# A change to a kernel

A Trainium2 kernel in Tile. Each change is traced through the code before it is run; then its result is given, and at the end why.

## The inputs

From the reference program:

~~~python
kernel_name = 'mk_gnn_ffn_d1_gnn_r8_b6500b'
def setup_inputs(seed: int=0):
    np.random.seed(seed)
    _w = jnp.asarray
    def _rec_inputs():
        import jax
        import jax.numpy as jnp
        _gk = jax.random.key(seed)
        x = -0.0002928 + 1 * jax.random.normal(jax.random.fold_in(_gk, 1), (2048, 256), jnp.float32)
        _s = jax.random.randint(jax.random.fold_in(_gk, 2), (32768,), 0, 2048, jnp.int32)
        _d = jax.random.randint(jax.random.fold_in(_gk, 3), (32768,), 0, 2048, jnp.int32)
        _loop = jnp.arange(2048, dtype=jnp.int32)
        src = jnp.concatenate([_s, _d, _loop])
        dst = jnp.concatenate([_d, _s, _loop])
        _o = jnp.argsort(dst, stable=True)
        src = src[_o]
        dst = dst[_o]
        edge_weight = 0.000469736 + 0.999927 * jax.random.normal(jax.random.fold_in(_gk, 12), (67584,), jnp.float32)
        node_vec1 = jax.random.uniform(jax.random.fold_in(_gk, 13), (2048, 1), jnp.float32, 0.0, 1)
        return (x, src, dst, edge_weight, node_vec1)
    x, src, dst, edge_weight, node_vec1 = _rec_inputs()
    def _L0_gnn_setup():
        import jax, jax.numpy as jnp
        import numpy as np
        IN_FEATURES = 2048
        OUT_FEATURES = 2048
        NNZ = 125000
        BATCH = 256
        key = jax.random.key(seed)
        k1, k2, k3 = jax.random.split(key, 3)
        x = jax.random.normal(k1, (IN_FEATURES, BATCH), dtype=jnp.float32)
        values = jax.random.normal(k2, (NNZ,), dtype=jnp.float32)
        indices = jax.random.randint(k3, (2, NNZ), 0, OUT_FEATURES, dtype=jnp.int64)
        bias = jnp.zeros((OUT_FEATURES, 1), dtype=jnp.float32)
        return {'x': x, 'values': values, 'indices': indices, 'bias': bias}
    _L0_gnn_all = _L0_gnn_setup()
    _L0_gnn_in = {k: v for k, v in _L0_gnn_all.items() if k in ()}
    del _L0_gnn_all
    def _L0_ffn_setup():
        import jax, jax.numpy as jnp
        import numpy as np
        TOP_K = 2
        LN_EPS = 1e-05
        key = jax.random.key(seed)
        ks = jax.random.split(key, 8)
        B, S, D, E, H = (16, 1024, 256, 8, 1024)
        x = jax.random.normal(ks[0], (B, S, D), dtype=jnp.float32)
        Wr = jax.random.normal(ks[1], (D, E), dtype=jnp.float32) * 0.1
        br = jnp.zeros((E,), dtype=jnp.float32)
        ln_g = jnp.ones((E, D), dtype=jnp.float32)
        ln_b = jnp.zeros((E, D), dtype=jnp.float32)
        W1 = jax.random.normal(ks[2], (E, D, H), dtype=jnp.float32) * (1.0 / np.sqrt(D))
        b1 = jnp.zeros((E, H), dtype=jnp.float32)
        W2 = jax.random.normal(ks[3], (E, H, D), dtype=jnp.float32) * (1.0 / np.sqrt(H))
        b2 = jnp.zeros((E, D), dtype=jnp.float32)
        return {'x': x, 'Wr': Wr, 'br': br, 'ln_g': ln_g, 'ln_b': ln_b, 'W1': W1, 'b1': b1, 'W2': W2, 'b2': b2}
    _L0_ffn_all = _L0_ffn_setup()
    _L0_ffn_in = {k: v for k, v in _L0_ffn_all.items() if k in ('Wr', 'br', 'ln_g', 'ln_b', 'W1', 'b1', 'W2', 'b2')}
    del _L0_ffn_all
    return {'x': x, 'src': src, 'dst': dst, 'edge_weight': edge_weight, 'node_vec1': node_vec1, 'L0_ffn_Wr': _L0_ffn_in['Wr'], 'L0_ffn_br': _L0_ffn_in['br'], 'L0_ffn_ln_g': _L0_ffn_in['ln_g'], 'L0_ffn_ln_b': _L0_ffn_in['ln_b'], 'L0_ffn_W1': _L0_ffn_in['W1'], 'L0_ffn_b1': _L0_ffn_in['b1'], 'L0_ffn_W2': _L0_ffn_in['W2'], 'L0_ffn_b2': _L0_ffn_in['b2']}
~~~

## The kernel

This version passes the check below. Parts that the changes do not touch are left out, as marked.

~~~python
from contextlib import ExitStack
import concourse.bass as bass
import concourse.tile as tile
from concourse import mybir
from concourse._compat import with_exitstack
from concourse.bass import ds
from concourse.masks import make_identity
F32 = mybir.dt.float32
BF16 = mybir.dt.bfloat16
F16 = mybir.dt.float16
I32 = mybir.dt.int32
AF = mybir.ActivationFunctionType
OP = mybir.AluOpType
AX = mybir.AxisListType
PSUM = bass.MemoryType.PSUM
DRAM = bass.MemoryType.DRAM
WAITS = mybir.DependencyInfo(mybir.DependencyClass.Sync, mybir.DependencyReason.DATA)
P = 128
EPS = 1e-5
@with_exitstack
def kernel_body(
    ctx: ExitStack,
    tc: tile.TileContext,
    x: bass.AP,
    src: bass.AP,
    dst: bass.AP,
    edge_weight: bass.AP,
    node_vec1: bass.AP,
    Wr: bass.AP,
    br: bass.AP,
    ln_g: bass.AP,
    ln_b: bass.AP,
    W1: bass.AP,
    b1: bass.AP,
    W2: bass.AP,
    b2: bass.AP,
    out: bass.AP,
):
    nc = tc.nc
    N, D = x.shape
    NE, _, H = W1.shape
    E = src.shape[0]
    NB = N // P
    EJ = E // P
    KD = D // P
    KH = H // P
# ... lines 47 to 57 stand in the diff
    NF = (2 * N // P + NE - 1) // TT
    NU = NF + NE
    DX = D + NE
    RW = D + 4
    AHEAD = 2
    EARLY = 3
    consts = ctx.enter_context(tc.tile_pool(name="consts", bufs=1))
    small = ctx.enter_context(tc.tile_pool(name="small", bufs=2))
    dram = ctx.enter_context(tc.tile_pool(name="dram", bufs=1, space=DRAM))
    gnn = ctx.enter_context(ExitStack())
    xpool = gnn.enter_context(tc.tile_pool(name="xpool", bufs=1))
    first_i = xpool.tile([P, 1], I32, name="first_i")
    nc.sync.dma_start(first_i, dst.rearrange("(p j) -> p j", p=P)[:, 0:1])
# ... lines 71 to 91 stand in the diff
    nc.gpsimd.iota(jp, pattern=[[1, P]], base=0, channel_multiplier=-1)
    before = consts.tile([P, P], BF16, name="before")
    nc.vector.tensor_scalar(before, jp, 0.0, None, op0=OP.is_gt)
    ones = consts.tile([P, P], F32, name="ones")
    nc.vector.memset(ones, 1.0)
    ones_b = consts.tile([P, P], BF16, name="ones_b")
    nc.vector.memset(ones_b, 1.0)
    iota_p = consts.tile([P, P], F32, name="iota_p")
    nc.gpsimd.iota(iota_p, pattern=[[1, P]], base=0, channel_multiplier=0,
                   allow_small_or_imprecise_dtypes=True)
    eps_sb = consts.tile([P, 1], F32, name="eps_sb")
    nc.vector.memset(eps_sb, EPS)
    eps2_sb = consts.tile([P, 1], F32, name="eps2_sb")
    nc.vector.memset(eps2_sb, EPS * EPS)
    tok1 = consts.tile([P, NB, 4], F16, name="tok1")
    nc.gpsimd.iota(tok1, pattern=[[P, NB], [0, 4]], base=1, channel_multiplier=1,
                   allow_small_or_imprecise_dtypes=True)
    spare_r = consts.tile([P, TT], F32, name="spare_r")
    nc.gpsimd.iota(spare_r, pattern=[[P, TT]], base=N, channel_multiplier=1,
                   allow_small_or_imprecise_dtypes=True)
    seen = consts.tile([P, NE], F32, name="seen")
    nc.gpsimd.iota(seen, pattern=[[NB, NE]], base=0, channel_multiplier=0,
                   allow_small_or_imprecise_dtypes=True)
    lists = consts.tile([P, P], F32, name="lists")
    slot_e = consts.tile([P, NU], F32, name="slot_e")
    tile_0 = consts.tile([P, TT, NU], F32, name="tile_0")
    slot_i = consts.tile([1, NU + 2], I32, name="slot_i")
    xr_d = dram.tile([N + TS, RW], F32, name="xr_d")
    y_d = dram.tile([N + TS, D], F32, name="y_d")
    cols_d = dram.tile([NE, P, KH + 2 * KD], F32, name="cols_d")
    none = consts.tile([P, RW], F32, name="none")
    nc.vector.memset(none, 0.0)
    nc.vector.memset(none[:, D:D + 2], -1.0)
    iota_b = consts.tile([P, P], BF16, name="iota_b")
# ... lines 126 to 193 stand in the diff
            nc.vector.bn_aggr(mv[:, b, :], bn[:, b, :])
    prep = pool("prep", 2)
# ... lines 196 to 233 stand in the diff
        nc.vector.tensor_tensor(r, rest, w2[:, :, i - 1, 0], OP.subtract)
        nc.scalar.copy(w2[:, :, i, :], r[:, :, None].to_broadcast([P, P, 2]))
        parts[q] = (k2, w2, r)
# ... lines 237 to 327 stand in the diff
                        get_run(q + 4)
# ... lines 329 to 432 stand in the diff
        for b in range(NB):
            nc.vector.tensor_scalar(acc[:, b, :D], acc[:, b, :D], nv_c[:, b:b + 1], None,
# ... lines 435 to 442 stand in the diff
        ) as ps_any:
            off = anyp.tile([P, NB], F32, name="off", bufs=1)
            nc.gpsimd.iota(off, pattern=[[-P, NB]], base=0, channel_multiplier=0,
                           allow_small_or_imprecise_dtypes=True)
            with tc.For_i(0, E // P, 1) as t:
                cells = []
                for name, a, dt in (("s_t", src, I32), ("d_t", dst, I32),
                                    ("w_t", edge_weight, F32)):
                    cell = anyp.tile([P, 1], dt, name=name)
                    nc.sync.dma_start(cell, by_tile(a)[ds(t, 1)].rearrange("t p o -> (t p) o"))
                    cells.append(cell)
                s_t, d_t, w_t = cells
                g = anyp.tile([P, DX], F32, name="g")
                nc.gpsimd.indirect_dma_start(
                    out=g,
                    out_offset=None,
                    in_=xn_d[:, :],
                    in_offset=bass.IndirectOffsetOnAxis(ap=d_t, axis=0),
# ... lines 461 to 463 left out
                s_b = anyp.tile([P, NB], F32, name="s_b")
                nc.vector.tensor_scalar(s_b, off, s_f, None, op0=OP.add)
                for b in range(NB):
                    hot = anyp.tile([P, P], F32, name="hot")
                    nc.vector.tensor_scalar(hot, iota_p, s_b[:, b:b + 1], w_t, op0=OP.is_equal,
                                            op1=OP.mult)
                    ps = ps_any.tile([P, DX], F32, name="ps")
                    nc.tensor.matmul(ps, hot, g, start=True, stop=True)
                    nc.vector.tensor_add(acc[:, b, :], acc[:, b, :], ps)
    right = lambda name, bufs, **k: ctx.enter_context(
        tc.tile_pool(name=name, bufs=bufs, side="right", reuse_waits="tile", **k))
# ... lines 475 to 477 left out
    ps_x = ctx.enter_context(tc.tile_pool(name="ps_x", bufs=1, side="right", space=PSUM))
    ps_r = ctx.enter_context(tc.tile_pool(name="ps_r", bufs=1, side="right", space=PSUM))
    route_s = ctx.enter_context(ExitStack())
    route = route_s.enter_context(
        tc.tile_pool(name="route", bufs=2, side="right", reuse_waits="tile"))
    def new_set(pool, i, n=TT):
        return (
            pool.tile([P, n, RW], F32, name=f"xs{i}"),
            pool.tile([P, KD, H], F32, name=f"w1_{i}"),
            pool.tile([P, KH, D], F32, name=f"w2_{i}"),
            pool.tile([P, KH + 2 * KD], F32, name=f"ec{i}"),
            pool.tile([P, D], F32, name=f"b2_{i}"),
        )
    def new_head(pool, i, n=TT):
        return (
            pool.tile([P, KD, n * P], F32, name=f"xeT{i}"),
            pool.tile([P, n], F32, name=f"wt{i}"),
            pool.tile([P, n, D], F32, name=f"b2w{i}"),
# ... lines 496 to 500 left out
    tos = [wpool.tile([P, TT], I32, name=f"to_i{i}") for i in range(AHEAD + 6)]
# ... lines 502 to 504 left out
    for i in range(EARLY + NF):
        k = i - EARLY if i - EARLY < LAST else i - EARLY + 1
        if k < NF:
            whole.append(Slot(k if i >= EARLY else i, TT, i % len(sets), i % (AHEAD + 2), i % 2,
# ... lines 509 to 512 left out
    with tc.manual_schedule(engines=ALL - {ET.Pool}):
# ... lines 514 to 517 left out
        def square(b):
            sq = route.tile([P, D], F32, name="sq")
            nc.scalar.activation(sq, acc[:, b, :D], AF.Square, bias=less_m[:, b:b + 1], scale=1.0,
                                 accum_out=squares[:, b:b + 1])
# ... lines 522 to 525 left out
        def roots(s):
            s["sd"] = sd2 = route.tile([P, 2, s["n"]], F32, name=f"sd2{s['i']}", bufs=1)
# ... lines 528 to 530 left out
        def scales(s):
            b0 = s["b"]
# ... lines 533 to 718 left out
        nc.gpsimd.iota(over, pattern=[[-N, NE]], base=P - 1, channel_multiplier=0,
                       allow_small_or_imprecise_dtypes=True)
        enough = route.tile([P, NE], F32, name="enough", bufs=1)
        nc.gpsimd.iota(enough, pattern=[[N, NE]], base=TS, channel_multiplier=0,
                       allow_small_or_imprecise_dtypes=True)
# ... lines 724 to 726 left out
        nc.gpsimd.iota(place1, pattern=[[1, TS]], base=1, channel_multiplier=0,
                       allow_small_or_imprecise_dtypes=True)
# ... lines 729 to 745 left out
        def load_slot(s):
            e = ds(offs[s.i], 1)
            tk = slotp.tile([P, TT], F32, name="tk")
            for t in range(s.n):
                pick = slotp.tile([P, P], F32, name="pick", bufs=1)
                nc.vector.scalar_tensor_tensor(pick, iota_p, tile_0[:, t, s.i:s.i + 1], lists,
                                               op0=OP.is_equal, op1=OP.mult,
                                               accum_out=tk[:, t:t + 1])
# ... lines 754 to 760 left out
        def head(s):
            xs = sets[s.set][0]
            pt = ps_x.tile([P, KD, TS], F32, name="px")
# ... lines 764 to 776 left out
        def set_weights(s):
# ... lines 778 to 783 left out
            nc.vector.tensor_mul(wr, mine, xs[:, :s.n, D + 2:D + 4])
            nc.vector.tensor_reduce(wt, wr, AX.X, OP.add)
            for t in range(s.n):
                nc.scalar.activation(b2w[:, t, :], b2r, AF.Copy, scale=wt[:, t:t + 1])
        def layer_1(s, between={}):
            xs, w1, w2, ec, b2r = sets[s.set]
            xeT = heads[s.head][0]
            hT = slotp.tile([P, KH, TS], F32, name="hT")
            for c in range(KH):
# ... lines 793 to 795 left out
                for k in range(KD):
                    nc.tensor.matmul(ph, w1[:, k, c * P:(c + 1) * P], xeT[:, k, :],
                                     start=(k == 0), stop=(k == KD - 1))
                nc.scalar.activation(hT[:, c, :s.n * P], ph, AF.Gelu, bias=ec[:, c:c + 1],
                                     scale=1.0)
            return hT
        def layer_2(s, hT, put, between={}):
            w2 = sets[s.set][2]
            xeT, wt, b2w = heads[s.head]
            for t in range(s.n):
                if t in between:
                    between[t]()
                py = ps_y.tile([P, D], F32, name="py")
                for c in range(KH):
                    nc.tensor.matmul(py, hT[:, c, t * P:(t + 1) * P], w2[:, c, :],
                                     start=(c == 0), stop=(c == KH - 1))
                ys = slotp.tile([P, D], F32, name="ys")
                nc.vector.scalar_tensor_tensor(ys, py, wt[:, t:t + 1], b2w[:, t, :], op0=OP.mult,
                                               op1=OP.add)
                put(s, t, ys)
        def put_y(s, t, ys):
            st = nc.gpsimd.indirect_dma_start(
                out=y_d[:, :],
                out_offset=bass.IndirectOffsetOnAxis(ap=tos[s.to][:, t:t + 1], axis=0),
                in_=ys,
                in_offset=None,
                compute_op=OP.add,
            )
            group = f"slot{s.early}{s.i}"
            tc.declare_no_dep(st.ins, group=group, reason="rows are unique in a slot")
            tc.add_to_no_dep_group(group, st.ins)
        def put_out(s, t, ys):
            st = nc.gpsimd.indirect_dma_start(
                out=out,
                out_offset=bass.IndirectOffsetOnAxis(ap=tos[s.to][:, t:t + 1], axis=0),
                in_=ys,
                in_offset=None,
                bounds_check=N - 1,
                oob_is_err=False,
            )
            tc.declare_no_dep(st.ins, group="last", reason="rows are unique in a slot")
            tc.add_to_no_dep_group("last", st.ins)
        def run_slot(s, nxt, *more):
            for m in more:
                load_slot(m)
            hT = layer_1(s)
            if nxt is not None:
                head(nxt)
            layer_2(s, hT, put_y)
        for u in range(EARLY):
            nc.vector.tensor_copy(sets[u][0], none[:, None, :].to_broadcast([P, TT, RW]))
            get_weights(whole[u], W1[u:u + 1], cols_d[u:u + 1], W2[u:u + 1], b2[u:u + 1])
# ... lines 848 to 860 stand in the diff
                logits(first_b)
                best(first_b, 0)
            elif p == NA // 2:
                best(first_b, 1)
                count(first_b)
                sum_counts(first_b)
                shares(first_b)
                nc.scalar.activation(warm, eps_sb, AF.Sqrt)
            elif p == NA // 2 + 1:
                choose(first_b)
        gnn.close()
        ps_h = ctx.enter_context(tc.tile_pool(name="ps_h", bufs=3, space=PSUM))
        ps_y = ctx.enter_context(tc.tile_pool(name="ps_y", bufs=2, space=PSUM))
        set_shares(first_b)
        places(first_b)
        roots(last_b)
        enlist(first_b)
        pt = choose_rows(first_b)
        scale_rows(whole[0], pt)
# ... lines 880 to 887 left out
        nc.scalar.activation(warm, eps_sb, AF.Gelu)
# ... lines 889 to 897 left out
        nc.vector.tensor_tensor(lists, listed[:, 1, :], lists_0, OP.add)
        _, offs = nc.values_load_multi_w_load_instructions(
            slot_i[0:1, :NU], engines=[mybir.EngineType.SP], min_val=0, max_val=NE - 1,
            skip_runtime_bounds_check_because="a count of at most NE - 1 ends",
# ... lines 902 to 907 left out
        more_w = ctx.enter_context(tc.tile_pool(name="more_w", bufs=1, reuse_waits="tile"))
        sets += [new_set(more_w, 3), new_set(more_w, 4, 1)]
        heads += [new_head(more_w, 2), new_head(more_w, 3, 1), new_head(more_w, 4, 1)]
        y_rows = more_w.tile([P, TT, D], F32, name="y_rows")
# ... lines 912 to 916 left out
    _, (n_whole, n_half) = nc.values_load_multi_w_load_instructions(
        slot_i[0:1, NU:NU + 2], min_val=0, max_val=NF,
        skip_runtime_bounds_check_because="the sums of the experts' slots",
    )
    at = lambda ss, i: ss[i] if i < len(ss) else None
    with ExitStack() as nest:
        for u in range(SURE - 1, len(whole)):
            s = whole[u]
            nest.enter_context(tc.If(n_whole > s.i))
# ... lines 926 to 943 left out
def kernel(**inputs):
# ... lines 945 to 949 left out
    for name in _INS:
        a = np.ascontiguousarray(inputs[name])
        arrays[f"in_{name}"] = a
        args.append(nc.dram_tensor(f"in_{name}", a.shape, mybir.dt.from_np(a.dtype),
                                   kind="ExternalInput").ap())
    args.append(nc.dram_tensor("out_0", (2048, 256), F32, kind="ExternalOutput").ap())
# ... lines 956 to 959 left out
~~~

## The check

Each version is built for the chip and then run in the instruction-level simulator with its race detector on. The run must end, and the outputs must be finite and agree with the reference within bounds. A version can fail by a data race, a semaphore race, a deadlock, NaN or inf, wrong values, a read of memory that it has not written, or a refusal by the build. The simulator fills memory that was never written with NaN and refuses most reads of bytes that still belong to an earlier tile. Tile gives a tile its slot at its first write; tiles of one tag take their slots in the order in which the code first writes them, while other ready work may be reordered; a deadlock over slots is found when the kernel is built.

## Change 1, to the kernel above

~~~diff
--- before.py
+++ after.py
@@ -47,11 +47,13 @@
     GC = 2
     NG = N // GC
     GQ = NG // P
-    RK = NB * GC
-    GB = P // GC
-    GH = GB // 2
-    QP = P // RK
-    CB = 4
+    KW = P // GC
+    LO = 64
+    HI = N // LO
+    GH = P // 4
+    GM = GH // 4
+    RUN = EJ + P
+    GROUPS = (1, 1, 2, 2, 2, 2, 2, 2, 2)
     TS = 256
     TT = TS // P
     SURE = (2 * N // P - NE) // TT
@@ -71,21 +73,26 @@
     acc = consts.tile([P, NB, DX], F32, name="acc")
     xv = x.rearrange("(b p) d -> p b d", p=P)
     xn_sb = xpool.tile([P, NB, DX], F32, name="xn_sb")
+    wr_sb = consts.tile([P, KD, NE], F32, name="wr_sb")
+    nc.scalar.dma_start(wr_sb, Wr.rearrange("(k p) e -> p k e", p=P))
+    nv_rows = small.tile([NB, P], F32, name="nv_rows", bufs=1)
+    nc.scalar.dma_start(nv_rows, node_vec1.rearrange("(b p) o -> b (p o)", p=P))
     for q in range(4):
         s = slice(q * NB // 4, (q + 1) * NB // 4)
         (nc.sync, nc.scalar)[q % 2].dma_start(acc[:, s, :D], xv[:, s, :])
-    nv_rows = small.tile([NB, P], F32, name="nv_rows", bufs=1)
-    nc.sync.dma_start(nv_rows, node_vec1.rearrange("(b p) o -> b (p o)", p=P))
     b1_rows = small.tile([NE * KH, P], F32, name="b1_rows", bufs=1)
     nc.sync.dma_start(b1_rows, b1.rearrange("e (c p) -> (e c) p", p=P))
     g_rows = small.tile([NE * KD, P], F32, name="g_rows", bufs=1)
     nc.sync.dma_start(g_rows, ln_g.rearrange("e (k p) -> (e k) p", p=P))
     be_rows = small.tile([NE * KD, P], F32, name="be_rows", bufs=1)
     nc.sync.dma_start(be_rows, ln_b.rearrange("e (k p) -> (e k) p", p=P))
-    wr_sb = consts.tile([P, KD, NE], F32, name="wr_sb")
-    nc.scalar.dma_start(wr_sb, Wr.rearrange("(k p) e -> p k e", p=P))
     br_sb = consts.tile([P, NE], F32, name="br_sb")
     nc.scalar.dma_start(br_sb, bass.AP(tensor=br.tensor, offset=br.offset, ap=[[0, P], [1, NE]]))
+    rows_d = xpool.tile([P, EJ + 1], I32, name="rows_d")
+    nc.vector.memset(rows_d[:, EJ:], N)
+    flat = lambda n: bass.AP(tensor=dst.tensor, offset=dst.offset, ap=[[EJ, P - 1], [1, n]])
+    nc.sync.dma_start(rows_d[:P - 1, :], flat(EJ + 1))
+    nc.sync.dma_start(rows_d[P - 1:, :EJ], dst.rearrange("(p j) -> p j", p=P)[P - 1:, :])
     ident = consts.tile([P, P], F32, name="ident")
     make_identity(nc, ident)
     jp = consts.tile([P, P], I32, name="jp")
@@ -126,68 +133,96 @@
     nc.vector.tensor_copy(iota_b, iota_p)
     iota_h = consts.tile([P, P], F16, name="iota_h")
     nc.vector.tensor_copy(iota_h, iota_p)
+    iota_1 = consts.tile([P, HI], BF16, name="iota_1")
+    nc.vector.tensor_scalar(iota_1, iota_p[:, :HI], 1.0, None, op0=OP.add)
+    mid_k = consts.tile([P, KW], F32, name="mid_k")
+    nc.vector.tensor_scalar(mid_k, iota_p[:, :KW], 0.5, None, op0=OP.add)
+    firsts = consts.tile([P, P], F32, name="firsts")
+    nc.gpsimd.iota(firsts, pattern=[[P, 2], [GH // 2, 2], [GH, 4], [GC, GM]], base=0,
+                   channel_multiplier=0, allow_small_or_imprecise_dtypes=True)
+    col_q = consts.tile([P, GQ], F32, name="col_q")
+    nc.gpsimd.iota(col_q, pattern=[[GC * P, GQ]], base=0, channel_multiplier=0,
+                   allow_small_or_imprecise_dtypes=True)
+    own_p = consts.tile([P, P], F32, name="own_p")
+    col_p = consts.tile([P, 1], F32, name="col_p")
+    nc.vector.scalar_tensor_tensor(own_p, firsts, 1.0, ident, op0=OP.mult, op1=OP.mult,
+                                   accum_out=col_p)
     col0 = consts.tile([P, GQ], F32, name="col0")
-    nc.gpsimd.iota(col0, pattern=[[GC * P, GQ]], base=0, channel_multiplier=GC,
-                   allow_small_or_imprecise_dtypes=True)
-    col16 = consts.tile([P, GQ], F32, name="col16")
-    nc.vector.tensor_scalar(col16, col0, -float(NB), None, op0=OP.mult)
-    colm = consts.tile([P, GQ], F32, name="colm")
-    nc.vector.tensor_scalar(colm, col0, -1.0, -0.5, op0=OP.mult, op1=OP.add)
-    colp = consts.tile([P, GQ], F32, name="colp")
-    nc.vector.tensor_scalar(colp, col0, 1.0, -0.5, op0=OP.mult, op1=OP.add)
-    c15 = consts.tile([P, 1], F32, name="c15")
-    nc.vector.memset(c15, 1.5)
-    cols_1 = gnn.enter_context(tc.tile_pool(name="cols_1", bufs=CB))
-    ps_s = gnn.enter_context(tc.tile_pool(name="ps_s", bufs=2, space=PSUM))
+    nc.vector.tensor_scalar(col0, col_q, col_p, None, op0=OP.add)
+    edge = consts.tile([P, GQ, 3], F32, name="edge")
+    nc.vector.tensor_tensor(edge, col0[:, :, None].to_broadcast([P, GQ, 3]),
+                            iota_p[:, None, :3].to_broadcast([P, GQ, 3]), OP.add)
+    nc.vector.tensor_scalar(edge, edge, -0.5, None, op0=OP.add)
+    cols_1 = gnn.enter_context(tc.tile_pool(name="cols_1", bufs=GROUPS[-1]))
+    ps_s = gnn.enter_context(tc.tile_pool(name="ps_s", bufs=3, space=PSUM))
     edges = gnn.enter_context(ExitStack())
-    cols_0 = edges.enter_context(tc.tile_pool(name="cols_0", bufs=CB))
+    cols_0 = edges.enter_context(tc.tile_pool(name="cols_0", bufs=6))
     pool = lambda name, bufs, **k: edges.enter_context(tc.tile_pool(name=name, bufs=bufs, **k))
     find = pool("find", 1)
     one_d = lambda t: t.rearrange("(e o) -> e o", o=1)
     wins = [None] * GQ
     runs = [None] * GQ
-    used_q = find.tile([P, GQ], F32, name="used_q")
-    blk = find.tile([P, GQ], F32, name="blk")
-    blk_i = find.tile([P, GQ], I32, name="blk_i")
+    used_q = find.tile([P, GQ, GC], F32, name="used_q")
+    less = find.tile([P, GQ], F32, name="less")
+    base = find.tile([P, GQ], F32, name="base")
+    base_i = find.tile([P, GQ], I32, name="base_i")
     mid = find.tile([P, GQ], F32, name="mid")
-    at = find.tile([P, GQ], F32, name="at")
-    at_i = find.tile([P, GQ], I32, name="at_i")
-    def find_blocks(pf, q0, q1):
-        less = find.tile([P, GQ, P], F32, name="less")
-        l = less[:, q0:q1, :]
-        nc.vector.tensor_tensor(l, pf[:, None, :].to_broadcast([P, q1 - q0, P]),
-                                col0[:, q0:q1, None].to_broadcast([P, q1 - q0, P]), OP.is_lt)
-        nc.vector.tensor_reduce(blk[:, q0:q1], l, AX.X, OP.add)
-        nc.vector.tensor_scalar(blk[:, q0:q1], blk[:, q0:q1], -1.0, 0.0, op0=OP.add, op1=OP.max)
-        nc.vector.tensor_copy(blk_i[:, q0:q1], blk[:, q0:q1])
-        nc.vector.tensor_scalar(mid[:, q0:q1], blk[:, q0:q1], float(EJ), EJ / 2, op0=OP.mult,
-                                op1=OP.add)
+    signs = find.tile([P, GQ, 3], F32, name="signs")
+    at = find.tile([P, GQ, 3], F32, name="at")
+    at_i = find.tile([P, GQ, GC], I32, name="at_i")
+    n_d = find.tile([P, GQ, GC], F32, name="n_d")
+    half = find.tile([P, GQ, GC], F32, name="half")
+    off = find.tile([P, GQ, GC], F32, name="off")
+    centre = find.tile([P, GQ, GC], F32, name="centre")
+    def find_run(pf, q):
+        junk = find.tile([P, P], F32, name="less_1")
+        nc.vector.tensor_scalar(junk, pf, col0[:, q:q + 1], None, op0=OP.is_lt, op1=OP.add,
+                                accum_out=less[:, q:q + 1])
+    def get_runs(q0, q1, q2):
+        r = slice(q0, q1)
+        nc.vector.tensor_scalar(base[:, r], less[:, r], -1.0, 0.0, op0=OP.add, op1=OP.max)
+        nc.vector.tensor_scalar(base[:, r], base[:, r], float(EJ), float(E - RUN), op0=OP.mult,
+                                op1=OP.min)
+        nc.vector.tensor_copy(base_i[:, r], base[:, r])
+        nc.vector.tensor_scalar(mid[:, r], base[:, r], RUN / 2, None, op0=OP.add)
+        for q in range(q0, q2):
+            get_run(q)
     def get_run(q):
-        runs[q] = find.tile([P, EJ], I32, name="run", bufs=3)
+        runs[q] = find.tile([P, RUN], I32, name="run", bufs=3)
         nc.gpsimd.indirect_dma_start(
             out=runs[q],
             out_offset=None,
-            in_=dst.rearrange("(p j) -> p j", p=P),
-            in_offset=bass.IndirectOffsetOnAxis(ap=blk_i[:, q:q + 1], axis=0),
+            in_=one_d(dst),
+            in_offset=bass.IndirectOffsetOnAxis(ap=base_i[:, q:q + 1], axis=0),
         )
-    def count_before(q):
-        sign = find.tile([P, EJ], BF16, name="sign")
-        nc.scalar.activation(sign, runs[q], AF.Sign, bias=colp[:, q:q + 1], scale=-1.0,
-                             accum_out=at[:, q:q + 1])
+    def count_before(q, ends=range(3)):
+        for i in ends:
+            sign = find.tile([P, RUN], BF16, name="sign")
+            nc.scalar.activation(sign, runs[q], AF.Sign, bias=edge[:, q, i:i + 1], scale=-1.0,
+                                 accum_out=signs[:, q, i:i + 1])
     def get_win(q):
-        a = at[:, q:q + 1]
-        nc.vector.scalar_tensor_tensor(a, a, 0.5, mid[:, q:q + 1], op0=OP.mult, op1=OP.add)
-        nc.vector.tensor_scalar(at_i[:, q:q + 1], a, float(E - P), None, op0=OP.min)
+        nc.vector.scalar_tensor_tensor(at[:, q, :], signs[:, q, :], 0.5,
+                                       mid[:, q:q + 1].to_broadcast([P, 3]), op0=OP.mult,
+                                       op1=OP.add)
+        nc.vector.tensor_scalar(at_i[:, q, :], at[:, q, :GC], float(E - KW), None, op0=OP.min)
         wins[q] = []
-        for name, t, dt in (("s", src, I32), ("d", dst, I32), ("w", edge_weight, F32)):
+        for name, t, dt in (("s", src, I32), ("w", edge_weight, F32)):
             w = find.tile([P, P], dt, name=f"win_{name}", bufs=3)
-            nc.gpsimd.indirect_dma_start(
-                out=w,
-                out_offset=None,
-                in_=one_d(t),
-                in_offset=bass.IndirectOffsetOnAxis(ap=at_i[:, q:q + 1], axis=0),
-            )
+            for j in range(GC):
+                nc.gpsimd.indirect_dma_start(
+                    out=w[:, j * KW:(j + 1) * KW],
+                    out_offset=None,
+                    in_=one_d(t),
+                    in_offset=bass.IndirectOffsetOnAxis(ap=at_i[:, q, j:j + 1], axis=0),
+                )
             wins[q].append(w)
+        nc.vector.tensor_scalar(off[:, q, :], at[:, q, :GC], -float(E - KW), 0.0, op0=OP.add,
+                                op1=OP.max)
+        nc.vector.tensor_tensor(n_d[:, q, :], at[:, q, 1:], at[:, q, :GC], OP.subtract)
+        nc.vector.tensor_scalar(half[:, q, :], n_d[:, q, :], 0.5, None, op0=OP.mult)
+        nc.vector.scalar_tensor_tensor(centre[:, q, :], n_d[:, q, :], -0.5, off[:, q, :],
+                                       op0=OP.mult, op1=OP.subtract)
+        nc.vector.tensor_scalar(used_q[:, q, :], n_d[:, q, :], float(KW), None, op0=OP.min)
     def block_stats(bn, mv, t, blocks):
         for b in blocks:
             nc.vector.bn_stats(bn[:, b, :], t[:, b, :D])
@@ -196,38 +231,42 @@
     keys = pool("keys", 3)
     hotl = pool("hotl", 2)
     hotr = pool("hotr", 2)
-    rowsp = pool("rowsp", 3)
+    rowsp = pool("rowsp", 2)
+    sums = pool("sums", 3)
     ps_k = pool("ps_k", 1, space=PSUM)
-    ps_a = pool("ps_a", 3, space=PSUM)
+    ps_a = pool("ps_a", 2, space=PSUM)
     two = lambda t, g, n: t[:, g * GH:(g + 1) * GH, None, :].to_broadcast([P, GH, n // 2, 2])
-    pair = lambda n: iota_b[:, None, :n].rearrange("p o (n t) -> p o n t", t=2) \
-                                        .to_broadcast([P, GH, n // 2, 2])
+    pair = lambda t, n: t[:, None, :n].rearrange("p o (n t) -> p o n t", t=2) \
+                                      .to_broadcast([P, GH, n // 2, 2])
     parts = {}
     def keys_of(q):
-        s_i, d_i, _ = wins[q]
-        cl = prep.tile([P, P], F32, name="cl")
-        nc.scalar.activation(cl, d_i, AF.Identity, bias=col16[:, q:q + 1], scale=float(NB))
-        b_i = prep.tile([P, P], I32, name="b_i")
-        nc.vector.tensor_scalar(b_i, s_i, 7, None, op0=OP.arith_shift_right)
+        s_i, _ = wins[q]
+        away = prep.tile([P, GC, KW], F32, name="away")
+        for j in range(GC):
+            nc.scalar.activation(away[:, j, :], mid_k, AF.Abs, bias=centre[:, q, j:j + 1],
+                                 scale=1.0)
+        h_i = prep.tile([P, P], I32, name="h_i")
+        nc.vector.tensor_scalar(h_i, s_i, 6, None, op0=OP.arith_shift_right)
+        h_1 = prep.tile([P, P], F32, name="h_1")
+        nc.scalar.activation(h_1, h_i, AF.Identity, bias=1.0, scale=1.0)
         f = prep.tile([P, 2, P], F32, name="f")
-        nc.vector.scalar_tensor_tensor(f[:, 0, :], b_i, -float(P), s_i, op0=OP.mult, op1=OP.add)
-        nc.vector.tensor_tensor(f[:, 1, :], cl, b_i, OP.add)
+        nc.vector.scalar_tensor_tensor(f[:, 0, :], h_i, -float(LO), s_i, op0=OP.mult, op1=OP.add)
+        for j in range(GC):
+            nc.vector.scalar_tensor_tensor(f[:, 1, j * KW:(j + 1) * KW], away[:, j, :],
+                                           half[:, q, j:j + 1], h_1[:, j * KW:(j + 1) * KW],
+                                           op0=OP.is_lt, op1=OP.mult)
         return f
     def turn_keys(q, f):
         pk = ps_k.tile([P, 3, P], F32, name="pk")
         for i in range(2):
             nc.tensor.transpose(pk[:, i, :], f[:, i, :], ident)
-        nc.tensor.transpose(pk[:, 2, :], wins[q][2], ident)
+        nc.tensor.transpose(pk[:, 2, :], wins[q][1], ident)
         w2 = keys.tile([P, P, 3, 2], BF16, name="w2")
         nc.scalar.copy(w2[:, :, 0, :], pk[:, 2, :, None].to_broadcast([P, P, 2]))
         k2 = keys.tile([P, 2, P, 2], BF16, name="k2")
         for i in range(2):
             nc.scalar.copy(k2[:, i], pk[:, i, :, None].to_broadcast([P, P, 2]))
         parts[q] = (k2, w2, pk[:, 2, :])
-        own = prep.tile([P, P], F32, name="own")
-        nc.scalar.activation(own, wins[q][1], AF.Abs, bias=colm[:, q:q + 1], scale=1.0)
-        nc.scalar.activation(own, own, AF.Relu, bias=c15, scale=-1.0,
-                             accum_out=used_q[:, q:q + 1])
     def next_part(q, i):
         k2, w2, rest = parts[q]
         r = prep.tile([P, P], F32, name=f"r{i}")
@@ -237,91 +276,168 @@
     def make_hots(n):
         k2, w2, _ = parts[n // 4]
         g = n % 4
-        hl = hotl.tile([P, GH, P], BF16, name="hl")
+        hl = hotl.tile([P, GH, LO], BF16, name="hl")
         nc.vector.tensor_tensor(hl.rearrange("p g (n t) -> p g n t", t=2),
-                                two(k2[:, 0], g, P), pair(P), OP.is_equal)
-        eq = hotr.tile([P, GH, RK], BF16, name="eq")
+                                two(k2[:, 0], g, LO), pair(iota_b, LO), OP.is_equal)
+        eq = hotr.tile([P, GH, HI], BF16, name="eq")
         nc.vector.tensor_tensor(eq.rearrange("p g (n t) -> p g n t", t=2),
-                                two(k2[:, 1], g, RK), pair(RK), OP.is_equal)
-        hr = hotr.tile([P, GH, 3, RK], BF16, name="hr")
+                                two(k2[:, 1], g, HI), pair(iota_1, HI), OP.is_equal)
+        hr = hotr.tile([P, GH, 3, HI], BF16, name="hr")
         w = w2[:, g * GH:(g + 1) * GH].rearrange("p g i t -> p (g i) t")
         nc.vector.tensor_tensor(
             hr.rearrange("p g i (n t) -> p (g i) n t", t=2),
-            eq[:, :, None, :].to_broadcast([P, GH, 3, RK]),
-            w[:, :, None, :].to_broadcast([P, GH * 3, RK // 2, 2]), OP.mult)
+            eq[:, :, None, :].to_broadcast([P, GH, 3, HI]),
+            w[:, :, None, :].to_broadcast([P, GH * 3, HI // 2, 2]), OP.mult)
         return hl, hr
     def make_cols(n, hl, hr):
         cb, h = n // 2, n % 2
         if h == 0:
-            ads[cb] = dram.tile([P, NB, P], F32, name="ad", bufs=CB)
-        ad_v = ads[cb].rearrange("(m j) b r -> (j b) m r", m=GB // QP)
-        ar = rowsp.tile([P, GH // QP, P], F32, name="ar")
-        for m0 in range(0, GH // QP, 4):
-            pa = ps_a.tile([P, 4, P], F32, name="pa")
-            for m in range(4):
-                for i in range(3):
-                    for j in range(QP):
-                        g = (m0 + m) * QP + j
-                        nc.tensor.matmul(pa[j * RK:(j + 1) * RK, m, :], hr[:, g, i, :],
-                                         hl[:, g, :], start=(i == 0), stop=(i == 2),
-                                         tile_position=(0, j * RK))
-            nc.scalar.copy(ar[:, m0:m0 + 4, :], pa)
-        nc.sync.dma_start(ad_v[:, h * GH // QP:(h + 1) * GH // QP, :], ar)
-        if h == 1:
-            acs[cb] = (cols_0, cols_1)[cb // CB % 2].tile([P, NB, P], F32, name="ac")
-            nc.sync.dma_start(acs[cb], ads[cb])
+            ars[cb] = rowsp.tile([P, HI, LO], F32, name="ar")
+        pa = ps_a.tile([P, GC, GM * LO], F32, name="pa")
+        for m in range(GM):
+            for i in range(3):
+                for c in range(4):
+                    for j in range(GC):
+                        k = slice(j * KW, (j + 1) * KW)
+                        nc.tensor.matmul(pa[c * HI:(c + 1) * HI, j, m * LO:(m + 1) * LO],
+                                         hr[k, c * GM + m, i, :], hl[k, c * GM + m, :],
+                                         start=(i == 0), stop=(i == 2),
+                                         tile_position=(j * KW, c * HI))
+        nc.scalar.copy(
+            ars[cb][:, h * HI // 2:(h + 1) * HI // 2, :].rearrange("p (m j) l -> p j m l", j=GC),
+            pa.rearrange("p j (m l) -> p j m l", l=LO))
+    def turn_cols(cb):
+        acs[cb] = (cols_1 if cb >= NB - GROUPS[-1] else cols_0).tile([P, HI, LO], F32, name="ac")
+        nc.vector.transpose(acs[cb].rearrange("p h l -> p l h"),
+                            ars[cb].rearrange("p d l -> p l d"))
     def dense(g, b):
-        pa = ps_s.tile([P, 2, 512], F32, name="py1")
-        for i in range(2):
-            for c in range(CB):
-                nc.tensor.matmul(pa[:, i, :DX], acs[g * CB + c][:, b + i, :],
-                                 xn_sb[:, g * CB + c, :], start=(c == 0), stop=(c == CB - 1))
+        pa = ps_s.tile([P, 512], F32, name="py1")
+        for c in group_of[g]:
+            nc.tensor.matmul(pa[:, :DX], acs[c].rearrange("p h l -> p (h l)")[:, b * P:(b + 1) * P],
+                             xn_sb[:, c, :], start=(c == group_of[g][0]),
+                             stop=(c == group_of[g][-1]))
         return b, pa
     def add(b, pa):
-        nc.vector.tensor_add(acc[:, b:b + 2, :], acc[:, b:b + 2, :], pa[:, :, :DX])
-    ads, acs = {}, {}
+        nc.vector.tensor_add(acc[:, b, :], acc[:, b, :], pa[:, :DX])
+    def add_later(b, pa):
+        k = b % 4
+        if k == 0:
+            sums_of[0] = sums.tile([P, 4, DX], F32, name="sum")
+        nc.scalar.copy(sums_of[0][:, k, :], pa[:, :DX])
+        if k == 3:
+            nc.gpsimd.dma_start(acc[:, b - 3:b + 1, :], sums_of[0], accum_op=OP.add)
+    group_of = []
+    for n in GROUPS:
+        c0 = sum(GROUPS[:len(group_of)])
+        group_of.append(range(c0, c0 + n))
+    sums_of, ars = {}, {}
+    acs = {}
     ET = mybir.EngineType
     ALL = {ET.DVE, ET.Pool, ET.PE, ET.Activation, ET.SP}
     with tc.manual_schedule(engines=ALL):
+        nc.scalar.activation(small.tile([P, 1], F32, name="warm_s", bufs=1), eps_sb, AF.Sqrt)
         first = find.tile([P, 1], F32, name="first")
         nc.vector.tensor_copy(first, first_i)
         diag = find.tile([P, P], F32, name="diag")
         nc.vector.tensor_scalar(diag, ident, first, None, op0=OP.mult)
-        pf = ps_s.tile([P, 2, 512], F32, name="py1")[:, 0, :P]
+        pf = ps_s.tile([P, 512], F32, name="py1")[:, :P]
         nc.tensor.matmul(pf, ones, diag, start=True, stop=True)
-        find_blocks(pf, 0, 1)
-        get_run(0)
-        find_blocks(pf, 1, GQ)
-        get_run(1)
+        find_run(pf, 0)
+        get_runs(0, 1, 1)
+        for q in range(1, GQ):
+            find_run(pf, q)
+        get_runs(1, GQ, 2)
         bn = small.tile([P, NB, 6], F32, name="bn", bufs=1)
         mv = small.tile([P, NB, 2], F32, name="mv", bufs=1)
         block_stats(bn, mv, acc, range(0, 4))
         count_before(0)
         get_win(0)
-        block_stats(bn, mv, acc, range(4, 8))
+        xTs = {}
+        def turn_x(b0):
+            pt = ps_s.tile([P, 512], F32, name="py1").rearrange("p (b r) -> p b r", r=P)
+            for b in range(2):
+                for k in range(KD):
+                    nc.tensor.transpose(pt[:, KD * b + k, :],
+                                        acc[:, b0 + b, k * P:(k + 1) * P], ident)
+            xTs[b0] = rowsp.tile([P, 2 * KD, P], F32, name="xT", bufs=4)
+            nc.scalar.copy(xTs[b0], pt)
+        def weigh_x(b0):
+            pl = ps_s.tile([P, 512], F32, name="py1")
+            for b in range(4):
+                for k in range(KD):
+                    nc.tensor.matmul(pl[:, b * NE:(b + 1) * NE],
+                                     xTs[b0 + b // 2 * 2][:, KD * (b % 2) + k, :],
+                                     wc[:, k, :], start=(k == 0), stop=(k == KD - 1))
+            nc.scalar.copy(acc[:, b0:b0 + 4, D:],
+                           pl[:, :4 * NE].rearrange("p (b e) -> p b e", e=NE))
+        def turn_columns():
+            tr = ps_k.tile([P, 3, P], F32, name="pk").rearrange("p a b -> p (a b)")
+            nt = NE * KH + 2 * NE * KD + NB
+            cols = consts.tile([P, nt], F32, name="cols")
+            o = 0
+            for rows in (b1_rows, g_rows, be_rows, nv_rows):
+                m = rows.shape[0]
+                nc.tensor.transpose(tr[:, o:o + m], rows, ident[:m, :m])
+                o += m
+            for k in range(KD):
+                nc.tensor.matmul(tr[:, nt:nt + NE], ones, wr_sb[:, k, :], start=(k == 0),
+                                 stop=(k == KD - 1))
+            nc.scalar.copy(cols, tr[:, :nt])
+            wc = consts.tile([P, KD, NE], F32, name="wc")
+            nc.vector.scalar_tensor_tensor(
+                wc, tr[:, None, nt:nt + NE].to_broadcast([P, KD, NE]), -1.0 / D, wr_sb,
+                op0=OP.mult, op1=OP.add)
+            return cols, wc
+        def spread_columns():
+            by_e = consts.tile([P, NE, KH + 2 * KD], F32, name="by_e")
+            o = 0
+            for lo, m in ((0, KH), (KH, KD), (KH + KD, KD)):
+                nc.vector.tensor_copy(by_e[:, :, lo:lo + m],
+                                      cols[:, o:o + NE * m].rearrange("p (e n) -> p e n", n=m))
+                o += NE * m
+            nc.sync.dma_start(cols_d.rearrange("e p c -> p e c"), by_e)
+        turn_x(0)
+        turn_x(2)
+        block_stats(bn, mv, acc, range(4, NB))
+        sd = small.tile([P, NB], F32, name="sd", bufs=1)
+        nc.scalar.activation(sd, mv[:, :, 1], AF.Sqrt, bias=eps_sb, scale=1.0)
+        f0 = keys_of(0)
+        turn_keys(0, f0)
         count_before(1)
+        next_part(0, 1)
+        next_part(0, 2)
         get_win(1)
         get_run(2)
         get_run(3)
-        block_stats(bn, mv, acc, range(8, 10))
-        turn_keys(0, keys_of(0))
-        f1 = keys_of(1)
-        next_part(0, 1)
-        next_part(0, 2)
-        turn_keys(1, f1)
+        cols, wc = turn_columns()
+        nv_c = cols[:, NE * (KH + 2 * KD):]
+        rs = small.tile([P, NB], F32, name="rs", bufs=1)
+        nc.vector.reciprocal(rs, sd)
+        shift = small.tile([P, NB], F32, name="shift", bufs=1)
+        nc.vector.scalar_tensor_tensor(shift, mv[:, :, 0], -1.0, rs, op0=OP.mult, op1=OP.mult)
+        def scale_x(b):
+            nc.scalar.activation(xn_sb[:, b, :D], acc[:, b, :D], AF.Identity,
+                                 bias=shift[:, b:b + 1], scale=rs[:, b:b + 1])
+            nc.vector.tensor_scalar(acc[:, b, :D], acc[:, b, :D], nv_c[:, b:b + 1], None,
+                                    op0=OP.add)
         hots = {0: make_hots(0)}
-        late = []
         NH = 2 * NB
-        for n in range(NH):
+        jobs, ready, last_g = [], 0, len(GROUPS) - 1
+        for n in range(NH + 1):
             q = n // 4
             if n + 1 < NH:
                 hots[n + 1] = make_hots(n + 1)
             f = None
-            if n % 4 == 0 and q + 1 < GQ:
+            if n == 0:
+                f = keys_of(1)
+            if n % 4 == 0 and q + 1 < GQ and n:
                 if q + 2 < GQ:
                     count_before(q + 2)
                 next_part(q + 1, 1)
             elif n % 4 == 1 and q + 1 < GQ:
+                if n == 1:
+                    count_before(q + 2)
+                    next_part(q + 1, 1)
                 if q + 2 < GQ:
                     get_win(q + 2)
                     if q + 4 < GQ:
@@ -329,104 +445,70 @@
                 next_part(q + 1, 2)
             elif n % 4 == 3 and q + 2 < GQ:
                 f = keys_of(q + 2)
-            for p in late:
-                add(*p)
-            late = []
-            make_cols(n, *hots.pop(n))
-            g, k = divmod(n - 2 * CB - 1, 2 * CB)
-            if g >= 0 and k < 2 * CB - 1:
-                for b in range(2 * k, 2 * k + (4 if k == 2 * CB - 2 else 2), 2):
-                    late.append(dense(g, b))
+            if n % 2 == 0 and n:
+                turn_cols(n // 2 - 1)
+            if n < NH:
+                make_cols(n, *hots.pop(n))
+            while ready < last_g and 2 * group_of[ready][-1] + 3 <= n:
+                jobs += [(ready, b) for b in range(NB)]
+                ready += 1
+            done = 0
+            while jobs and (done < 8 or n == NH):
+                done += len(group_of[jobs[0][0]])
+                add_later(*dense(*jobs.pop(0)))
             if f is not None:
-                turn_keys(q + 2, f)
+                turn_keys(1 if n == 0 else q + 2, f)
             if n == 0:
-                block_stats(bn, mv, acc, range(10, NB))
-                sd = small.tile([P, NB], F32, name="sd", bufs=1)
-                nc.scalar.activation(sd, mv[:, :, 1], AF.Sqrt, bias=eps_sb, scale=1.0)
-                rs = small.tile([P, NB], F32, name="rs", bufs=1)
-                nc.vector.reciprocal(rs, sd)
-                shift = small.tile([P, NB], F32, name="shift", bufs=1)
-                nc.vector.scalar_tensor_tensor(shift, mv[:, :, 0], -1.0, rs, op0=OP.mult,
-                                               op1=OP.mult)
+                for b in range(4, 8, 2):
+                    turn_x(b)
+                for b in range(4):
+                    scale_x(b)
+                weigh_x(0)
+                weigh_x(4)
             if n == 1:
-                tr = ps_k.tile([P, 3, P], F32, name="pk").rearrange("p a b -> p (a b)")
-                nt = NE * KH + 2 * NE * KD + NB
-                cols = consts.tile([P, nt], F32, name="cols")
-                o = 0
-                for rows in (b1_rows, g_rows, be_rows, nv_rows):
-                    m = rows.shape[0]
-                    nc.tensor.transpose(tr[:, o:o + m], rows, ident[:m, :m])
-                    o += m
-                for k in range(KD):
-                    nc.tensor.matmul(tr[:, nt:nt + NE], ones, wr_sb[:, k, :], start=(k == 0),
-                                     stop=(k == KD - 1))
-                nc.scalar.copy(cols, tr[:, :nt])
-                nv_c = cols[:, NE * (KH + 2 * KD):]
-                by_e = consts.tile([P, NE, KH + 2 * KD], F32, name="by_e")
-                o = 0
-                for lo, m in ((0, KH), (KH, KD), (KH + KD, KD)):
-                    nc.vector.tensor_copy(by_e[:, :, lo:lo + m],
-                                          cols[:, o:o + NE * m].rearrange("p (e n) -> p e n", n=m))
-                    o += NE * m
-                nc.sync.dma_start(cols_d.rearrange("e p c -> p e c"), by_e)
-                wc = consts.tile([P, KD, NE], F32, name="wc")
-                nc.vector.scalar_tensor_tensor(
-                    wc, tr[:, None, nt:nt + NE].to_broadcast([P, KD, NE]), -1.0 / D, wr_sb,
-                    op0=OP.mult, op1=OP.add)
-            if 2 <= n < 6:
-                for b in range(4 * (n - 2), 4 * (n - 1)):
-                    nc.scalar.activation(xn_sb[:, b, :D], acc[:, b, :D], AF.Identity,
-                                         bias=shift[:, b:b + 1], scale=rs[:, b:b + 1])
-            if 4 <= n < 8:
-                b0 = 4 * (n - 4)
-                pl = ps_s.tile([P, 2, 512], F32, name="py1")
-                for b in range(4):
-                    for k in range(KD):
-                        nc.tensor.matmul(pl[:, 0, b * NE:(b + 1) * NE], xT[:, 2 * b + k, :],
-                                         wc[:, k, :], start=(k == 0), stop=(k == KD - 1))
-                nc.scalar.copy(xn_sb[:, b0:b0 + 4, D:],
-                               pl[:, 0, :4 * NE].rearrange("p (b e) -> p b e", e=NE))
-            if 3 <= n < 7:
-                b0 = 4 * (n - 3)
-                pt = ps_s.tile([P, 2, 512], F32, name="py1").rearrange("p a (b r) -> p (a b) r",
-                                                                       r=P)
-                for b in range(4):
-                    for k in range(KD):
-                        nc.tensor.transpose(pt[:, 2 * b + k, :],
-                                            xn_sb[:, b0 + b, k * P:(k + 1) * P], ident)
-                xT = rowsp.tile([P, GH // QP, P], F32, name="ar")
-                nc.scalar.copy(xT, pt)
-            if 6 <= n < 10:
-                for b in range(4 * (n - 6), 4 * (n - 5)):
-                    nc.scalar.activation(acc[:, b, :D], acc[:, b, :D], AF.Identity,
-                                         bias=nv_c[:, b:b + 1], scale=1.0)
-            if n == 8:
+                for b in range(8, 12, 2):
+                    turn_x(b)
+                for b in range(4, 8):
+                    scale_x(b)
+                weigh_x(8)
+            if n == 2:
+                for b in range(12, 16, 2):
+                    turn_x(b)
+                for b in range(8, 12):
+                    scale_x(b)
+                weigh_x(12)
+                for b in range(12, 16):
+                    scale_x(b)
+                nc.vector.tensor_tensor(xn_sb[:, :, D:], acc[:, :, D:],
+                                        rs[:, :, None].to_broadcast([P, NB, NE]), OP.mult)
+            if n == 3:
+                spread_columns()
                 less_m = small.tile([P, NB], F32, name="less_m", bufs=1)
                 nc.vector.scalar_tensor_tensor(less_m, mv[:, :, 0], -1.0, nv_c, op0=OP.mult,
                                                op1=OP.subtract)
-                nc.vector.tensor_tensor(acc[:, :, D:], xn_sb[:, :, D:],
-                                        sd[:, :, None].to_broadcast([P, NB, NE]), OP.mult)
                 nc.sync.dma_start(xr_d[N:, :].rearrange("(t p) c -> p t c", p=P),
                                   none[:, None, :].to_broadcast([P, TT, RW]))
                 nc.sync.dma_start(y_d[N:, :].rearrange("(t p) d -> p t d", p=P),
                                   none[:, None, :D].to_broadcast([P, TT, D]))
             if n == NH - 3:
-                used = small.tile([P, 1], F32, name="used", bufs=1)
-                nc.vector.tensor_reduce(used, used_q, AX.X, OP.add)
+                used = small.tile([P, 2], F32, name="used", bufs=1)
+                falls = find.tile([P, EJ], BF16, name="falls")
+                nc.vector.scalar_tensor_tensor(falls, rows_d[:, 1:], 1.0, rows_d[:, :EJ],
+                                               op0=OP.mult, op1=OP.is_lt,
+                                               accum_out=used[:, 1:2])
+                nc.vector.tensor_reduce(used[:, 0:1], used_q, AX.XY, OP.add)
+                nc.vector.scalar_tensor_tensor(used[:, 0:1], used[:, 1:2], -float(2 * E),
+                                               used[:, 0:1], op0=OP.mult, op1=OP.add)
                 used_i = small.tile([1, 1], I32, name="used_i", bufs=1)
                 pu = ps_k.tile([P, 3, P], F32, name="pk")[:, 0, :1]
-                nc.tensor.matmul(pu, ones, used, start=True, stop=True)
-                nc.vector.tensor_copy(used_i, pu[0:1, :])
-        for p in late:
-            add(*p)
-        late = []
+                nc.tensor.matmul(pu, ones, used[:, 0:1], start=True, stop=True)
+                nc.vector.tensor_scalar(used_i, pu[0:1, :], 0.0, None, op0=OP.max)
     edges.close()
     _, (n_used,) = nc.values_load_multi_w_load_instructions(
         used_i, min_val=0, max_val=E,
         skip_runtime_bounds_check_because="a count of edges",
     )
     xn_d = dram.tile([N, DX], F32, name="xn_d")
-    last_g = NB // CB - 1
     with tc.If(n_used < E):
         nc.sync.dma_start(xn_d.rearrange("(b p) d -> p b d", p=P), xn_sb)
         nc.sync.dma_start(acc[:, :, :D], xv)
@@ -435,8 +517,8 @@
                                     op0=OP.add)
         nc.vector.tensor_tensor(acc[:, :, D:], xn_sb[:, :, D:],
                                 sd[:, :, None].to_broadcast([P, NB, NE]), OP.mult)
-        for c in range(CB):
-            nc.vector.memset(acs[last_g * CB + c], 0.0)
+        for c in group_of[last_g]:
+            nc.vector.memset(acs[c], 0.0)
         by_tile = lambda t: t.rearrange("(t p o) -> t p o", p=P, o=1)
         with tc.tile_pool(name="any", bufs=2) as anyp, tc.tile_pool(
             name="ps_any", bufs=2, space=PSUM
@@ -848,13 +930,13 @@
         NP = NB // 2
         first_b, last_b = batch(0, 0, NA), batch(1, NA, NB - NA)
         warm = route.tile([P, 1], F32, name="warm", bufs=1)
-        late.append(dense(last_g, 0))
+        late = [dense(last_g, b) for b in range(2)]
         for p in range(NP):
-            if p + 1 < NP:
-                late.append(dense(last_g, 2 * p + 2))
-            add(*late.pop(0))
-            square(2 * p)
-            square(2 * p + 1)
+            for b in range(2 * p, 2 * p + 2):
+                if b + 2 < NB:
+                    late.append(dense(last_g, b + 2))
+                add(*late.pop(0))
+                square(b)
             if p == NA // 2 - 1:
                 roots(first_b)
                 scales(first_b)
~~~

### Trace

1. The hunks in order.
- Constants: `KW=64, LO=64, HI=32, GH=32, GM=8, RUN=656`; `GROUPS` sums to 16. RK, GB, QP and CB go.
- Loads: `wr_sb` and `nv_rows` move. `rows_d` [128,529] is new.
- Tables: `iota_1, mid_k, firsts, col_p, edge`. Pools: cols_1 has 2 bufs, ps_s 3, cols_0 6.
- Search: runs of 656, three counts each, two 64-wide windows per partition.
- Keys, hots, `make_cols`, `turn_cols` (DVE transpose replaces the DRAM trip), `dense`, `add_later` (accumulating DMA).
- Schedule: x is turned before normalisation. Jobs and `falls` are new.
- Fallback: memsets over `group_of[last_g]`. Tail: one block per `dense`.

2. PSUM: ps_s is 3 × 2048 B = 3 banks, `pk` (1536 B) 1 bank, `pa` [P,2,512] 4096 B × 2 = 4 banks. That makes 8 of 8. After `edges.close()` 3 of them stay, one fewer than the old ps_s held, so right-side pools gain room.

3. SBUF, from printed tiles padded to 32 B.
- consts 24800, small 2912, xpool 19072, cols_1 16384, cols_0 49152.
- find 15072, prep 7168, keys 7680, hotl 8192, hotr 16384.
- rowsp 2×8192+4×2048 = 24576; sums 3×4224 = 12672.
- Total 204064 B against about 212992 B usable (the Trainium skill's SBUF page: 224 KiB less 16 KiB). The room is 8928 B, so the printed tiles fit.

4. Do the columns map? `firsts` at p = 64a+32h+8c+m is 128a+16h+32c+2m, a four-level pattern of 128 values. `ident` with `accum_out` picks the diagonal. `col0` = 256q + that, and j adds 0 or 1. With n = 4q+g and g = 2a+h, `cb` = 2q+a, so the destination is 128cb+32c+(16h+2m+j). That is what `"p (m j) l -> p j m l"` writes as d = 16h+2m+j. The indices agree.

5. Does the search find the edges? `less` counts block starts below `col0`, and `base` is 528·(less−1), clamped to [0, 66928]. Sign sums give 2·count−656; halved, plus base+328, that is base+count. These are integers below 2^24. Three edges lie at most two degrees past a block end, mean 66, and RUN leaves 128 beyond. An overrun lowers a counted degree, hence `used`, and leads to the fallback. Gather ends: base+656 ≤ 67584, and at_i+64 ≤ 67584. Nothing is out of bounds.

6. Ownership: away = |k+0.5−n/2−off|, compared with n/2, holds for k = off..off+n−1. `off` is nonzero only for clamped windows. Keys are 0 or h+1 ≤ 32, against `iota_1` 1..32; lo < 64. All are exact in bf16. Foreign entries get key 0 and match nothing.

7. `falls`: partitions 0..126 load 529 elements; the last index is 126·528+528 = 67056. Partition 127 loads 528 and keeps the memset 2048. Every byte is written. A sorted `dst` gives 0, so `used` sums to 67584. The last `get_win(7)` is at n=21 and the read is at n=29.

8. Could `start=True` destroy a partial sum? For one m, i runs outside c and j. In bank j, quadrant c, the order is start, add, add, and only then m+1 starts. Clearing bits keeps the finished data. Could row tiles collide? Row tile j always writes bank j of `pa`, so rows 0 and 64 never share a bank. That is the warning of the PSUM page, and the index `j` in `pa[c * HI:(c + 1) * HI, j, ...]` meets it.

9. Transpose: input viewed (l,d), output (l,h). Each 32×32 block, partitions 32c+hi by d, becomes partitions 32c+d by hi. The Trainium skill's VectorE page gives independent 32×32 blocks, SBUF to SBUF. It does not settle the strided fp32 form, so that remains a risk of refusal. `acs` flattened is 64·hi+l = source. `dense` thus sums over destination rows of `xn_sb[:, c, :]`, as the fallback does with `d_t`.

10. Rotation of `ars` (2): at even n, `turn_cols(n//2-1)` precedes the allocation of `ars[n//2]`, whose slot held n//2−2, already turned. cols_0 (6): cb=6 at n=14 takes cb 0's slot, used up at n=4; cb=13 at n=28 takes cb 7's, whose group runs n=17..20. cb 14 and 15 use cols_1 at n=30 and 32. No slot is awaited from a later reader.

11. Jobs: group 0 is ready at n=3 (turned at n=2), 8 per trip; group 2 at n=9, 4 per trip; group 7 at n=29..32, with the last trip draining. b ascends, so each `sum` tile gets k=0..3 before its DMA.

12. `pk` has one buffer. Is `rest` read before reuse? Part 0: `next_part(0, 1)` comes before `turn_columns()`. Part 1: turned at the end of n=0, read at n=1. Part 2: n=3, then n=4. Part 7: n=23, then n=24, before `pu` at n=29. Hots for n=4 are made at n=3, after both `next_part(1, ·)` at n=1. Windows: win 3 (n=5) overwrites win 0, long turned. Run 3 waits on `count_before(0)`, which stands earlier.

13. x before change: `turn_x(0), (2)` stand before the loop; 4 and 6 come at n=0 ahead of `scale_x(4..7)` at n=1; 12 and 14 at n=2 ahead of `scale_x(12)`. xT has 4 slots: at n=1, 8 and 10 replace 0 and 2, read by `weigh_x(0)` at n=0. x·wc equals sd times the normalised logits since `wc` is centred, so `xn_sb[:, :, D:]` = that × rs is right. It is written at n=2, before the first dense at n=3.

14. Accumulating DMA: the DMA page warns that an access landing between read and write is lost unless the semaphore is awaited. Groups 0 and 1 both target `acc[:, 0:4, :]`. These DMAs carry no `declare_no_dep`, so tracked write-after-write dependences give the waits. The final `add` reads and writes `acc`, so it waits too. It is issued on gpsimd, as accumulation requires, fp32 on both sides.

15. Tail: `late` starts with two and a third is appended before each pop while `b + 2 < NB`: at most 3 live tiles in 3 buffers. In the fallback, memsets hit `acs[14], acs[15]`, still allocated in cols_1. The left-out lines might name a removed constant; nothing printed does.

16. Weighing: indices, slots and space close. The riskiest new access is the repeated DMA accumulation into `acc`, closed by tracked dependences on `nc.gpsimd.dma_start(acc[:, b - 3:b + 1, :], ...)`. Remaining doubt lies in builder acceptance of the strided transpose, the four-level iota and `bias=1.0`. The forecast is a pass.

Verdict before the run: it passes the check (chance of passing: 77 in 100).

### Result

The version passed the check. It also gave the right result on a Trainium2 chip.

## Why change 1 passed

A near version was refused by the build:

~~~text
ValueError: Not enough space for pool "sums" with 12.375 kb per partition, max_allocated=0 in MemoryType.SB. There was 8.9375 kb per partition left
  Pool allocated at kernel.py:160
  line 1039, in kernel: kernel_body(tc, *args)
~~~

From that version to this one:

~~~diff
--- before.py
+++ after.py
@@ -230,6 +230,6 @@
     prep = pool("prep", 2)
     keys = pool("keys", 3)
-    hotl = pool("hotl", 3)
-    hotr = pool("hotr", 3)
+    hotl = pool("hotl", 2)
+    hotr = pool("hotr", 2)
     rowsp = pool("rowsp", 2)
     sums = pool("sums", 3)
~~~

The printed message shows SBUF space as the tight place. The edge pools are open together. The change moves `cols_0` from four buffers to six and `cols_1` from four to two, each still 8192 B, so those two pools together keep their size; it enlarges `rowsp` and adds the new pool `sums`. One `hotl` buffer is 32·64·2 = 4096 B. One `hotr` buffer holds `eq`, 2048 B, and `hr`, 6144 B, so 8192 B.

The near version gave each pool a third buffer, 12288 B more. Its build had 8.9375 kb, 9152 B, left when `sums` asked for 3·4·264·4 = 12672 B, the 12.375 kb of the message. It was 3520 B short. With `hotl = pool("hotl", 2)` and `hotr = pool("hotr", 2)` the room before `sums` is 9152 + 12288 = 21440 B, and 8768 B remain after it. The deciding rule, that every open pool must fit in one partition, comes from the message; the sizes come from the code.

Two buffers are also enough for the order of use: `hots[n + 1] = make_hots(n + 1)` is written while `hots[n]` waits for `make_cols`, so two sets are live.

The accumulating DMAs on `acc[:, b - 3:b + 1, :]` need completion waits under the DMA page. None of them is declared free of dependences, and this version passed with the race detector on and gave the right result on the chip.

The trace in hindsight. The forecast was right. Step 3 decided it, and its sum of 204064 B recounts correctly from the printed tiles. Its "The room is 8928 B" is false for the build: the message implies 21440 − 12672 = 8768 B, so 160 B are missing from the step's count; the printed code does not show whether they lie in tiles not printed or in a smaller usable space. The result settles the doubts of steps 9 and 16: the strided fp32 `nc.vector.transpose`, the four-level iota and `bias=1.0` were accepted and gave right values on the chip. Step 14 rested on Tile tracking the accumulating DMA, which the run supports. Step 15 left removed names in unprinted lines open; the build settles that.

To carry over. When a change adds pools beside existing multi-buffered ones, add up every pool open at that point in bytes per partition, and recompute each buffer count against the number of tiles that are live at once.
